# A change to a kernel

A Trainium2 kernel in raw Bass. Each change is traced through the code before it is run; then its result is given, and at the end why.

## The inputs

From the reference program:

~~~python
kernel_name = 'mk_conv_attn_hybrid_d2_conv_nchw128_r4_a0959e'
~~~

The reference program's inputs, by name, type and shape:

~~~text
x: float32 [32, 32, 16, 25]
L0_conv_A_learned: float32 [25, 25]
L0_conv_A_flat: float32 [25, 25]
L0_conv_A_intra: float32 [25, 25]
L0_conv_A_inter: float32 [25, 25]
L0_conv_Wgc: float32 [32, 32]
L0_conv_bn_gc: float32 [4, 32]
L0_conv_Wb1: float32 [8, 32]
L0_conv_bn_b1: float32 [4, 8]
L0_conv_Wt1: float32 [8, 8, 5]
L0_conv_bn_t1: float32 [4, 8]
L0_conv_Wb2: float32 [8, 32]
L0_conv_bn_b2: float32 [4, 8]
L0_conv_Wt2: float32 [8, 8, 5]
L0_conv_bn_t2: float32 [4, 8]
L0_conv_Wb3: float32 [8, 32]
L0_conv_bn_b3: float32 [4, 8]
L0_conv_bn_p3: float32 [4, 8]
L0_conv_Wb4: float32 [8, 32]
L0_conv_bn_b4: float32 [4, 8]
L1_attn_rotation_params: float32 [1024]
L1_attn_entangle_params: float32 [1024]
L1_attn_Wq: float32 [32, 32]
L1_attn_Wk: float32 [32, 32]
L1_attn_Wv: float32 [32, 32]
L1_ffn_W: float32 [32, 32]
L1_ffn_V: float32 [32, 32]
L1_ffn_gamma: float32 [32]
L1_ffn_beta: float32 [32]
~~~

## The kernel

This version passes the check below. Parts that the changes do not touch are left out, as marked.

~~~python
from contextlib import ExitStack
import numpy as np
import concourse.bass as bass
from concourse import mybir
F32 = mybir.dt.float32
BF16 = mybir.dt.bfloat16
I32 = mybir.dt.int32
ALU = mybir.AluOpType
ACT = mybir.ActivationFunctionType
B, C, T, V = 32, 32, 16, 25
N = T * V
NB = 4
G = B // NB
PAIRS = G // 2
P = NB * C
BR, CB, K = 4, C // 4, 5
CH = C // 2
TT, MT = 4, 100
# ... lines 19 to 27 stand in the diff
RB = 8
TWO_ONES = float(np.frombuffer(np.uint32(0x3F803F80).tobytes(), np.float32)[0])
MEET = (2.0 ** -18) ** 2
# ... lines 31 to 36 left out
MIX_AT = _place(0, ("center", P), ("mean", P), ("wT", P), ("w", P), ("vT", P), ("avg4", P))
# ... lines 38 to 43 left out
def build(nc, x_tok, x, consts, out):
    with ExitStack() as ctx:
        def sb(name, shape, dt=F32):
            return ctx.enter_context(nc.sbuf_tensor(name, shape, dt))
        def sem(name):
            return ctx.enter_context(nc.semaphore(name))
        cst = sb("cst", [P, ALL_W])
        def c_(name, rows=P):
            o, w = COLUMNS[name]
            return cst[0:rows, o:o + w]
# ... lines 54 to 56 left out
        arena = sb("arena", [P, 2 * PROB + N])
# ... lines 58 to 61 left out
        wsc = sb("wsc", [P, P])
        diag = sb("diag", [P, P])
        flag = sb("flag", [1, 1], I32)
        ps = ctx.enter_context(nc.psum_tensor("ps", [P, 8, 512], F32))
        sq = [sb(f"sq{h}", [P, N])[:, :] for h in range(2)]
# ... lines 67 to 69 left out
        def stack(n):
            w = B * N // 2
            return stacks[:, n * w:(n + 1) * w].bitcast(BF16).rearrange("p (b n) -> p b n", n=N)
        ka, kb, qa, qb = (stack(n) for n in range(4))
        cut = [0]
        def piece(width, dt=F32):
            a = arena[:, cut[0]:cut[0] + width]
            cut[0] += width
            return a if dt == F32 else a.bitcast(dt)
        xk = [piece(4 * P) for _ in range(2)]
        xt = [piece(N) for _ in range(2)]
        y0 = [piece(N) for _ in range(2)]
        y4 = [piece(N) for _ in range(2)]
        zp = [piece(N + 2 * PAD) for _ in range(2)]
        u = [[piece(N) for _ in range(2)] for _ in range(2)]
# ... lines 85 to 97 stand in the diff
        rden = arena[:, 2 * PROB:2 * PROB + N]
        psum = cst[0:MT, MIX_AT:MIX_AT + NB * N].rearrange("p (b n) -> p b n", b=NB)
        nrm, sq2 = sq
        rs2 = prep[:, 0:N]
        xl2 = stacks[:, 0:G * 2 * N].rearrange("p (g n) -> p g n", g=G)
        def xs(g):
            return xl2[:, bass.ds(g, 1), 0:N].rearrange("p o n -> p (o n)")
        at_y = B * N // 2
        yb = stacks[:, at_y:at_y + (L + 1) * COLS].rearrange("p (s g c) -> p s g c", s=L + 1, g=G)
        at_y += (L + 1) * COLS
        ys, yd = (stacks[:, at_y + n * COLS:at_y + (n + 1) * COLS].rearrange("p (g c) -> p g c", g=G)
                  for n in range(2))
        at_y += 2 * COLS
# ... lines 111 to 117 stand in the diff
        bn_ln, bn_r, bn_s, bn_ms, bn_h = (col(4 + 3 * n, 3) for n in range(5))
        bn_s2, bn_h2 = col(19, 3), col(22, 3)
# ... lines 120 to 133 stand in the diff
                             "k1_ready", "q1_ready", "rk_ready", "rq_ready", "seconds", "parts_ready", "v_done",
                             "v_ready", "e_done", "es_ready", "e_step", "e_ready"))
        (s_done, e1_done, p_ready, part_sum, psum_ready, sums_done, vb_ready, pv_done, rden_ready, nrm_ready,
         t1_ready) = (
            sem(n) for n in ("s_done", "e1_done", "p_ready", "part_sum", "psum_ready", "sums_done", "vb_ready",
                             "pv_done", "rden_ready", "nrm_ready", "t1_ready"))
        centered2, sq2_ready, var2_done, ln2_ready, rs2_ready, xl2_ready, wx_done, stat_ready = (
            sem(n) for n in ("centered2", "sq2_ready", "var2_done", "ln2_ready", "rs2_ready", "xl2_ready",
                             "wx_done", "stat_ready"))
        bn_c, bn_pe, bn_act, wsc_ready, start_ok, cmp_c, cmp_pe, flag_ok, y_final, add_a, add_b = (
            sem(n) for n in ("bn_c", "bn_pe", "bn_act", "wsc_ready", "start_ok", "cmp_c", "cmp_pe", "flag_ok",
                             "y_final", "add_a", "add_b"))
        pre = [sem("pre0"), sem("pre1")]
        y_ok = [sem("y_ok0"), sem("y_ok1")]
# ... lines 148 to 153 stand in the diff
        @block.sync
        def _(sp):
            sp.dma_start(cst[:, LATE_W:], consts[:, LATE_W:]).then_inc(early_in, 16)
            def load_tokens(g, par):
# ... lines 158 to 194 stand in the diff
                sp.wait_ge(v_mixed, 2 * i + 2)
# ... lines 196 to 209 stand in the diff
                    sp.wait_ge(added, i + 1)
                    sp.dma_start(out[bass.ds(g, 1)].rearrange("o p n -> p (o n)"), at(outs, g)).then_inc(out_done, 16)
            sp.wait_ge(out_done, 16 * G)
        @block.gpsimd
        def _(pool):
            fills = [(zp[h][:, o:o + PAD], 0.0) for h in range(2) for o in (0, PAD + N)]
            fills += [(t[64:96, :, :].rearrange("p b n -> p (b n)").bitcast(F32), v) for t, v in ((kb, 0.0), (qb, TWO_ONES))]
            for n, (t, v) in enumerate(fills):
                if n:
                    pool.wait_ge(zeroed, n)
# ... lines 220 to 243 stand in the diff
                pool.wait_ge(nrm_ready, g + 1)
                nc.gpsimd.tensor_tensor(at(t0, g), at(t0, g), nrm, ALU.add).then_inc(t1_ready, 1)
            pool.wait_ge(v_ready, G + CREDIT)
            for par in range(2):
                values(par, par)
            with pool.Fori(0, PAIRS - 1) as i:
# ... lines 250 to 252 left out
            for par in range(2):
                residual(G - 2 + par)
            pool.wait_ge(y_final, 1)
            with pool.Fori(0, PAIRS) as i:
                g = 2 * i + 1
                nc.gpsimd.tensor_tensor(
                    at(outs, g).rearrange("p (c s) -> p c s", s=L), at(t0, g).rearrange("p (c s) -> p c s", s=L),
                    yb[:, 1:L + 1, bass.ds(g, 1), :].rearrange("p s o c -> p c (o s)"), ALU.add).then_inc(add_b, 1)
        @block.scalar
        def _(act):
            act.dma_start(cst[:, 0:LATE_W], consts[:, 0:LATE_W]).then_inc(late_in, 16)
            nc.scalar.preload_act_table_set("natural_log_exp_and_others")
            act.wait_ge(early_in, 16)
            nc.scalar.activation(dd, c_("al", MT), ACT.Abs, accum_out=rowsum)
            nc.scalar.activation(t2, c_("alT", MT), ACT.Abs).then_inc(abs_done, 1)
            nc.scalar.activation(bn_ln, c_("bn_v"), ACT.Ln, bias=c_("eps")).then_inc(act_c, 1)
# ... lines 269 to 275 left out
            def y_relu(i):
                for par in range(2):
                    act.wait_ge(mixed, 2 * i + par + 1)
                    nc.scalar.activation(y4[par], ps[:, 2 * par + 1, 0:N], ACT.Relu, bias=bn_h2[:, S_GC:S_GC + 1],
                                         scale=bn_s2[:, S_GC:S_GC + 1]).then_inc(y_ready, 1)
            def branches(i):
                for par in range(2):
                    act.wait_ge(branched, 2 * i + par + 1)
                    for lo, hi, f in ((0, 96, ACT.Relu), (96, P, ACT.Identity)):
# ... lines 285 to 290 stand in the diff
                    act.wait_ge(ts_ready, g + 1)
                    nc.scalar.activation(at(t0, g), ts[par], ACT.Relu,
                                         bias=bn_h2[:, S_POST:S_POST + 1]).then_inc(t0_ready, 1)
            def squares(i):
                for par in range(2):
                    act.wait_ge(centered, 2 * i + par + 1)
                    nc.scalar.activation(sq[par], ps[:, 4 + 2 * par, 0:N], ACT.Square).then_inc(sq_ready, 1)
            def inverse_roots(i):
                for par in range(2):
                    act.wait_ge(var_done, 2 * i + par + 1)
                    nc.scalar.activation(rstd[par], ps[:, 5 + 2 * par, 0:N], ACT.Ln,
                                         bias=c_("eps")).then_inc(ln_ready, 1)
                for par in range(2):
                    act.wait_ge(ln_ready, 2 * i + par + 1)
                    nc.scalar.activation(rstd[par], rstd[par], ACT.Exp, scale=-0.5).then_inc(rstd_ready, 1)
            def kq_firsts(i):
# ... lines 307 to 313 stand in the diff
            def v_and_squares(i):
                for par in range(2):
                    g = 2 * i + par
# ... lines 317 to 323 stand in the diff
            with act.Fori(0, PAIRS - 1) as i:
                squares(i)
                y_relu(i + 1)
# ... lines 327 to 331 left out
            squares(PAIRS - 1)
            inverse_roots(PAIRS - 1)
            kq_firsts(PAIRS - 1)
# ... lines 335 to 340 left out
            def outer(g, par, u):
                act.wait_ge(e1_done, 8 * g + u + 1)
                p = prob[par][:, u // 2, 2 * (u % 2):2 * (u % 2) + 2, :]
                nc.scalar.activation(p, p, ACT.Exp).then_inc(p_ready, 1)
            def norm2(g, step):
                if step == 0:
                    act.wait_ge(centered2, g + 1)
                    nc.scalar.activation(sq2, ps[:, 6, 0:N], ACT.Square).then_inc(sq2_ready, 1)
                elif step == 1:
                    act.wait_ge(var2_done, g + 1)
                    nc.scalar.activation(rs2, ps[:, 7, 0:N], ACT.Ln, bias=c_("eps")).then_inc(ln2_ready, 1)
                else:
                    act.wait_ge(ln2_ready, g + 1)
                    nc.scalar.activation(rs2, rs2, ACT.Exp, scale=-0.5).then_inc(rs2_ready, 1)
            def weights(g, par):
                first = isinstance(g, int)
# ... lines 357 to 373 stand in the diff
                    weights(2 * i + par, par)
            outer(G - 1, 1, 7)
            for g in (G - 2, G - 1):
                for step in range(3):
                    norm2(g, step)
            act.wait_ge(bn_c, 4)
            nc.scalar.activation(lnv, vv, ACT.Ln, bias=c_("eps")).then_inc(bn_act, 1)
            act.wait_ge(bn_act, 1)
            nc.scalar.activation(rsv, lnv, ACT.Exp, scale=-0.5).then_inc(bn_act, 1)
            nc.scalar.preload_act_table_set("sigmoid_and_others")
# ... lines 384 to 403 stand in the diff
            def link(ins, s=dve_c, c=count):
                c[0] += 1
                ins.then_inc(s, 1)
                dve.wait_ge(s, c[0])
            dve.wait_ge(early_in, 16)
# ... lines 409 to 411 left out
            link(nc.vector.tensor_scalar(dd, c_("ident", MT)[:, 0:MT], dcol, None, ALU.mult))
            link(nc.vector.tensor_tensor(bn_s, bn_r, c_("bn_g"), ALU.mult))
            link(nc.vector.tensor_tensor(bn_ms, bn_s, c_("bn_m"), ALU.mult))
# ... lines 415 to 429 left out
            def y_copy(i):
                for par in range(2):
                    dve.wait_ge(v_mixed, 2 * i + par + 1)
                    nc.vector.tensor_copy(y0[par], ps[:, 2 * par, 0:N]).then_inc(y0_ready, 1)
            def tap_inputs(i):
                for par in range(2):
                    g = 2 * i + par
                    z = zp[par]
                    dve.wait_ge(zp_ready, g + 1)
# ... lines 439 to 450 stand in the diff
                    nc.vector.scalar_tensor_tensor(out=ts[par], in0=ps[:, 2 * par + 1, 0:N],
                                                   scalar=bn_s2[:, S_POST:S_POST + 1], in1=xt[par],
                                                   op0=ALU.mult, op1=ALU.add).then_inc(ts_ready, 1)
            def norm(i):
# ... lines 455 to 461 stand in the diff
                for par in range(2):
                    g = 2 * i + par
                    dve.wait_ge(k1_ready, g + 1)
                    nc.vector.tensor_tensor(rk[par], ps[:, 4 + 2 * par, 0:N], kp[par][:, 0, :],
                                            ALU.subtract).then_inc(rk_ready, 1)
                    dve.wait_ge(q1_ready, g + 1)
                    nc.vector.tensor_tensor(rq[par], ps[:, 5 + 2 * par, 0:N], qp[par][:, 0, :],
                                            ALU.subtract).then_inc(rq_ready, 1)
            def parts(i):
                for par in range(2):
# ... lines 472 to 475 left out
                    for n, (r, p) in enumerate(((rk, kp), (rq, qp))):
                        dve.wait_ge(seconds, 2 * g + n + 1)
                        nc.vector.tensor_tensor(p[par][:, 2, :], r[par], p[par][:, 1, :],
                                                ALU.subtract).then_inc(parts_ready, 1)
            dve.wait_ge(x_in, 32)
# ... lines 481 to 483 left out
            with dve.Fori(0, PAIRS - 1) as i:
# ... lines 485 to 488 left out
                dve.wait_ge(x_in, 32 * i + 64)
# ... lines 490 to 493 left out
            parts(PAIRS - 1)
            def add_tiles(g, par, u):
                p = prob[par][:, u // 2, :, :]
                dst = psum[:, u // 2, :]
                n = 12 * g + 3 * (u // 2)
                dve.wait_ge(p_ready, 8 * g + u + 1)
                if u % 2 == 0:
                    nc.vector.tensor_tensor(dst, p[:, 0, :], p[:, 1, :], ALU.add).then_inc(part_sum, 1)
                else:
                    for k in (2, 3):
                        dve.wait_ge(part_sum, n + k - 1)
                        nc.vector.tensor_tensor(dst, dst, p[:, k, :], ALU.add).then_inc(part_sum, 1)
            def reciprocals(g, first=False):
                dve.wait_ge(sums_done, g + 1)
                if not first:
                    dve.wait_ge(nrm_ready, g)
                nc.vector.reciprocal(rden, ps[:, 5, 0:N]).then_inc(rden_ready, 1)
            def quotient(g, first=False):
                dve.wait_ge(pv_done, g + 1)
                dve.wait_ge(rden_ready, g + 1)
                if not first:
                    dve.wait_ge(t1_ready, g)
                nc.vector.tensor_tensor(nrm, ps[:, 4, 0:N], rden, ALU.mult).then_inc(nrm_ready, 1)
            def norm2(g):
                dve.wait_ge(rs2_ready, g + 1)
                nc.vector.tensor_tensor(xs(g).rearrange("p (s c) -> p s c", s=L),
                                        ps[:, 6, 0:N].rearrange("p (c s) -> p s c", s=L),
                                        rs2.rearrange("p (c s) -> p s c", s=L), ALU.mult).then_inc(xl2_ready, 1)
            def stats(g):
                dve.wait_ge(wx_done, g + 1)
                nc.vector.bn_stats(at(stat, g), ps[:, 7, 0:N]).then_inc(stat_ready, 1)
            def attend(g, par, products, norms):
                if products:
                    dve.wait_ge(sums_done, g)
                for u in range(8):
                    if u == 7 and norms:
                        stats(g - 2)
# ... lines 531 to 550 stand in the diff
            dve.wait_ge(stat_ready, G + CREDIT1)
            blink(nc.vector.bn_aggr(mv, stat[:, :, :].rearrange("p g s -> p (g s)")))
            blink(nc.vector.tensor_tensor(m2, mv[:, 0:1], mv[:, 0:1], ALU.mult))
            nc.vector.tensor_copy(mm[:, 0:1], mv[:, 0:1])
            blink(nc.vector.tensor_tensor(mm[:, 1:2], mv[:, 1:2], m2, ALU.add))
            dve.wait_ge(bn_pe, 1)
            nc.vector.tensor_copy(tot, ps[:, 5, 0:2]).then_inc(cmp_c, 1)
            dve.wait_ge(cmp_c, 1)
            nc.vector.tensor_tensor(m2, tot[:, 0:1], tot[:, 0:1], ALU.mult).then_inc(cmp_c, 1)
            dve.wait_ge(cmp_c, 2)
            blink(nc.vector.tensor_tensor(vv, tot[:, 1:2], m2, ALU.subtract))
            dve.wait_ge(bn_act, 2)
            blink(nc.vector.tensor_tensor(scl, rsv, c_("gamma"), ALU.mult))
            blink(nc.vector.tensor_scalar(diag[:, :], c_("ident"), scl, None, ALU.mult))
            blink(nc.vector.tensor_tensor(msc, tot[:, 0:1], scl, ALU.mult))
            blink(nc.vector.tensor_tensor(shf, c_("beta"), msc, ALU.subtract))
            nc.vector.memset(yb[:, 0, :, :], 0.0).then_inc(start_ok, 1)
            dve.wait_ge(bn_pe, 2)
            nc.vector.tensor_copy(wsc[:, :], ps[:, 6, 0:P]).then_inc(wsc_ready, 1)
            def chain(base):
                for h in range(2):
                    dve.wait_ge(y_ok[h], base + CREDIT)
# ... lines 573 to 584 stand in the diff
            nc.vector.tensor_scalar(yd, ys, MEET, None, ALU.is_le, ALU.add, accum_out=okc).then_inc(cmp_c, 1)
            dve.wait_ge(cmp_pe, 1)
            nc.vector.tensor_scalar(flag[0:1, 0:1], ps[0:1, 7, 0:1], float(P * COLS), None,
                                    ALU.not_equal).then_inc(flag_ok, 1)
# ... lines 589 to 597 stand in the diff
                nc.vector.tensor_tensor(
                    at(outs, g).rearrange("p (c s) -> p c s", s=L), at(t0, g).rearrange("p (c s) -> p c s", s=L),
                    yb[:, 1:L + 1, bass.ds(g, 1), :].rearrange("p s o c -> p c (o s)"), ALU.add).then_inc(add_a, 1)
# ... lines 601 to 609 stand in the diff
            pe.wait_ge(dve_c, 9)
            mm_(ps[0:MT, 2, 0:MT], c_("intraT", MT), ia, start=True, stop=True).then_inc(pe_c, 1)
            mm_(ps[0:MT, 3, 0:MT], c_("interT", MT), ia, start=True, stop=True).then_inc(pe_c, 1)
            pe.wait_ge(dve_c, 10)
            mm_(ps[0:MT, 0, 0:MT], c_("flatT", MT), t2, start=True, stop=True).then_inc(pe_c, 1)
            pe.wait_ge(late_in, 16)
            mm_(ps[:, 6, 0:P], c_("rotT"), c_("wqT"), start=True, stop=True).then_inc(pe_c, 1)
            mm_(ps[:, 7, 0:P], c_("entT"), c_("wkT"), start=True, stop=True).then_inc(pe_c, 1)
            pe.wait_ge(prep_done, 1)
            def mix_v(i):
                pe.wait_ge(x_tok_in, 32 * i + 32)
                for par in range(2):
                    if not isinstance(i, int):
                        pe.wait_ge(zp_ready, 2 * i + par - 1)
                    for tt in range(TT):
                        for h in range(2):
                            o = P * tt + NB * CH * h
                            last = mm_(ps[NB * CH * h:NB * CH * (h + 1), 2 * par, MT * tt:MT * tt + MT],
                                       xk[par][0:MT, o:o + NB * CH], mlo[:, h, :], start=True, stop=True,
                                       skip_group_check=True)
                    last.then_inc(v_mixed, 1)
            def mix_c(i):
                for par in range(2):
                    pe.wait_ge(y0_ready, 2 * i + par + 1)
                    if not isinstance(i, int):
                        pe.wait_ge(ts_ready, 2 * i + par - 1)
                    mm_(ps[:, 2 * par + 1, 0:N], c_("mix"), y0[par], start=True, stop=True).then_inc(mixed, 1)
            def branches(i):
                for par in range(2):
                    pe.wait_ge(y_ready, 2 * i + par + 1)
# ... lines 640 to 650 stand in the diff
                for par in range(2):
                    g = 2 * i + par
                    pe.wait_ge(t0_ready, g + 1)
                    pe.wait_ge(v_ready, g + 1)
                    mm_(ps[:, 4 + 2 * par, 0:N], c_("center"), at(t0, g), start=True, stop=True).then_inc(centered, 1)
            def variance(i):
                for par in range(2):
                    g = 2 * i + par
                    pe.wait_ge(sq_ready, g + 1)
                    pe.wait_ge(es_ready, g + 1)
                    mm_(ps[:, 5 + 2 * par, 0:N], c_("mean"), sq[par], start=True, stop=True).then_inc(var_done, 1)
            def project_kq(i):
                for par in range(2):
                    pe.wait_ge(xl_ready, 2 * i + par + 1)
                    mm_(ps[:, 4 + 2 * par, 0:N], aq[:, 1, :], xl[par], start=True, stop=True)
                    mm_(ps[:, 5 + 2 * par, 0:N], aq[:, 0, :], xl[par], start=True, stop=True).then_inc(kq_done, 1)
            def project_v(i):
                for par in range(2):
                    g = 2 * i + par
                    pe.wait_ge(rk_ready, g + 1)
                    for tt in range(TT):
                        last = mm_(ps[0:MT, 4 + 2 * par, P * tt:P * tt + P], xl[par][:, MT * tt:MT * tt + MT],
                                   c_("wvT"), start=True, stop=True, skip_group_check=True)
# ... lines 674 to 680 stand in the diff
            mix_c(0)
            branches(0)
            taps(0)
            with pe.Fori(0, PAIRS - 1) as i:
# ... lines 685 to 696 left out
            pe.wait_ge(one_rows, 16)
            pe.wait_ge(v_ready, G + CREDIT)
            pe.wait_ge(es_ready, G + CREDIT)
            def scores(g, u):
                if u >= 2 or not isinstance(g, int) or g > 0:
                    pe.wait_ge(e1_done, 8 * g + u - 1)
                for k in range(2):
                    o = MT * (2 * (u % 2) + k)
                    dst = ps[0:MT, 2 * (u % 2) + k, 0:N]
                    for kk, qq, rows, first in ((ka, qa, P, True), (kb, qb, 96, False)):
                        last = mm_(dst, kk[0:rows, bass.ds(NB * g + u // 2, 1), o:o + MT].rearrange("p o n -> p (o n)"),
                                   qq[0:rows, bass.ds(NB * g + u // 2, 1), :].rearrange("p o n -> p (o n)"),
                                   start=first, stop=not first)
                last.then_inc(s_done, 1)
            def sums(g, first):
                pe.wait_ge(part_sum, 12 * g + 12)
                if not first:
                    pe.wait_ge(rden_ready, g)
                for b in range(NB):
                    last = mm_(ps[C * b:C * b + C, 5, 0:N], c_("ones", MT), psum[:, b, :], start=True, stop=True,
# ... lines 717 to 722 stand in the diff
                        pe.wait_ge(nrm_ready, g)
                for b in range(NB):
                    last = mm_(ps[C * b:C * b + C, 4, 0:N], vb[:, par, P * k + C * b:P * k + C * b + C],
                               prob[par][:, b, k, :], start=(k == 0), stop=(k == TT - 1), skip_group_check=True)
                if k == TT - 1:
                    last.then_inc(pv_done, 1)
            def center2(g):
                pe.wait_ge(t1_ready, g + 1)
                pe.wait_ge(xl2_ready, g + 1)
                mm_(ps[:, 6, 0:N], c_("center"), at(t0, g), start=True, stop=True).then_inc(centered2, 1)
            def variance2(g):
                pe.wait_ge(sq2_ready, g + 1)
                pe.wait_ge(stat_ready, g + 1)
                mm_(ps[:, 7, 0:N], c_("mean"), sq2, start=True, stop=True).then_inc(var2_done, 1)
            def wx(g):
                pe.wait_ge(xl2_ready, g + 1 + CREDIT1)
                mm_(ps[:, 7, 0:N], c_("wT"), xs(g), start=True, stop=True).then_inc(wx_done, 1)
# ... lines 740 to 799 stand in the diff
    for k in range(n):
        m[k * r:k * r + r, k * c:k * c + c] = a
    return m
def _constants(i):
# ... lines 804 to 816 left out
    for j, name in enumerate(("bn_b1", "bn_b2", "bn_b3", "bn_b4")):
        bn[:, C * j:C * j + C, 1] = np.tile(i["L0_conv_" + name], (1, NB))
# ... lines 819 to 881 left out
~~~

## The check

Each version is built for the chip and then run in the instruction-level simulator with its race detector on. The run must end, and the outputs must be finite and agree with the reference within bounds. A version can fail by a data race, a semaphore race, a deadlock, NaN or inf, wrong values, a read of memory that it has not written, or a refusal by the build. The simulator fills memory that was never written with NaN and refuses most reads of bytes that still belong to an earlier tile.

## Change 1, to the kernel above

~~~diff
--- before.py
+++ after.py
@@ -19,9 +19,10 @@
 OUTER = (-2, -1, 1, 2)
 PAD = 4 * V
 BN_EPS = LN_EPS = 1e-5
-L = 16
+L = 10
 NC = N // L
-W = 10
+UNROLL = 5
+BANKS = (0, 1, 2, 3, 1)
 COLS = G * NC
 HALF = COLS // 2
 PROB = NB * TT * N
@@ -85,13 +86,15 @@
         mx, ts = y0, y4
         assert cut[0] <= PROB
         cut[0] = PROB
+        rstd = [piece(N) for _ in range(2)]
         xl = [piece(N) for _ in range(2)]
-        rstd = [piece(N) for _ in range(2)]
+        kp, qp = ([piece(3 * N // 2, BF16).rearrange("p (s n) -> p s n", n=N) for _ in range(2)]
+                  for _ in range(2))
         rk = [piece(N) for _ in range(2)]
         rq = [piece(N) for _ in range(2)]
-        kp, qp, ep = ([piece(3 * N // 2, BF16).rearrange("p (s n) -> p s n", n=N) for _ in range(2)]
-                      for _ in range(3))
-        sqk, sqq, es, er = sq, rstd, xl, rk
+        es = piece(N)
+        ep = piece(3 * N // 2, BF16).rearrange("p (s n) -> p s n", n=N)
+        sqk, sqq = sq, rstd
         assert cut[0] <= 2 * PROB + N
         prob = [arena[0:MT, h * PROB:(h + 1) * PROB].rearrange("p (b k n) -> p b k n", b=NB, k=TT)
                 for h in range(2)]
@@ -111,7 +114,7 @@
         outs = stacks[:, at_y:at_y + G * N].rearrange("p (g n) -> p g n", n=N)
         dk = nc.dram_tensor("dk", [G, 3, P, N], BF16, kind="Internal").ap()
         dq = nc.dram_tensor("dq", [G, 3, P, N], BF16, kind="Internal").ap()
-        de = nc.dram_tensor("de", [G, 2 * NB * RB, N], BF16, kind="Internal").ap()
+        de = nc.dram_tensor("de", [PAIRS, P, N], BF16, kind="Internal").ap()
         def col(n, w=1, rows=P):
             return small[0:rows, n:n + w]
         rowsum, dmax, dln, dcol = (col(n, 1, MT) for n in range(4))
@@ -120,14 +123,16 @@
         mv, mm, tot, m2, vv, lnv, rsv, scl, msc, shf, okc = (
             col(25, 2), col(27, 2), col(29, 2), *(col(n) for n in range(31, 39)))
         S_GC, S_Z, S_POST = 0, 1, 2
-        early_in, late_in, x_tok_in, x_in, one_rows, stack_in, out_done = (
-            sem(n) for n in ("early_in", "late_in", "x_tok_in", "x_in", "one_rows", "stack_in", "out_done"))
-        scratch_in = [sem("scratch_in0"), sem("scratch_in1")]
+        early_in, late_in, x_tok_in, x_in, one_rows, stack_in, e_rows_in, e_stored, out_done = (
+            sem(n) for n in ("early_in", "late_in", "x_tok_in", "x_in", "one_rows", "stack_in", "e_rows_in",
+                             "e_stored", "out_done"))
+        kq_stored = [sem("kq_stored0"), sem("kq_stored1")]
         zeroed, abs_done, dve_c, act_c, pe_c, prep_done = (
             sem(n) for n in ("zeroed", "abs_done", "dve_c", "act_c", "pe_c", "prep_done"))
-        v_mixed, y0_ready, mixed, y_ready, branched, zp_ready, mx_ready, u_ready, tapped, ts_ready, t0_ready = (
+        (v_mixed, y0_ready, mixed, y_ready, branched, zp_ready, mx_ready, u_ready, u_act, pooled, tapped, ts_ready,
+         t0_ready) = (
             sem(n) for n in ("v_mixed", "y0_ready", "mixed", "y_ready", "branched", "zp_ready", "mx_ready",
-                             "u_ready", "tapped", "ts_ready", "t0_ready"))
+                             "u_ready", "u_act", "pooled", "tapped", "ts_ready", "t0_ready"))
         (centered, sq_ready, var_done, ln_ready, rstd_ready, xl_ready, kq_done, k1_ready, q1_ready, rk_ready,
          rq_ready, seconds, parts_ready, v_done, v_ready, e_done, es_ready, e_step, e_ready) = (
             sem(n) for n in ("centered", "sq_ready", "var_done", "ln_ready", "rstd_ready", "xl_ready", "kq_done",
@@ -148,6 +153,10 @@
         CREDIT = 2
         CREDIT1 = 1
         CREDIT_DMA = 16
+        ACT_TAPS = (2, 3)
+        def tap_input(par, j, k):
+            o = PAD + V * OUTER[k] * (j + 1)
+            return u[par][j][C * k:C * k + C, :], zp[par][C * j:C * j + C, o:o + N]
         def at(t, g):
             return t[:, bass.ds(g, 1), :].rearrange("p o n -> p (o n)")
         block = ctx.enter_context(nc.Block())
@@ -158,37 +167,41 @@
                 sp.dma_start(xk[par][0:MT, :], x_tok[g]).then_inc(x_tok_in, 16)
             def load(g, par):
                 sp.dma_start(xt[par], x[g]).then_inc(x_in, 16)
-            def store_parts(i):
+            def block_in(dst, first, rows, src, g, done):
+                sp.dma_start(dst[first:first + rows, bass.ds(NB * g, NB), :], src).then_inc(done, 16)
+            def stack(i):
+                later = not isinstance(i, int) or i > 0
                 for par in range(2):
                     g = 2 * i + par
                     sp.wait_ge(parts_ready, 2 * g + 2)
                     for scratch, parts in ((dk, kp), (dq, qp)):
                         sp.dma_start(scratch[bass.ds(g, 1)].rearrange("o s p n -> p (o s) n"),
-                                     parts[par]).then_inc(scratch_in[par], 16)
-                    sp.wait_ge(e_ready, g + 1 + CREDIT)
-                    sp.dma_start(de[bass.ds(g, 1)].rearrange("o p n -> p (o n)"),
-                                 ep[par][0:2 * NB * RB, 2, :]).then_inc(scratch_in[par], 16)
-            def block_in(dst, first, rows, src, g):
-                sp.dma_start(dst[first:first + rows, bass.ds(NB * g, NB), :], src).then_inc(stack_in, 16)
-            def load_stacks(i):
-                for par in range(2):
-                    g = 2 * i + par
-                    if par or not isinstance(i, int) or i > 0:
-                        sp.wait_ge(stack_in, 16 * 14 * g)
-                    sp.wait_ge(scratch_in[par], 48 * i + 48 + CREDIT_DMA)
+                                     parts[par]).then_inc(kq_stored[par], 16)
+                for par in range(2):
+                    g = 2 * i + par
+                    if par or later:
+                        sp.wait_ge(stack_in, 16 * 12 * g)
+                    sp.wait_ge(kq_stored[par], 32 * i + 32 + CREDIT_DMA)
                     for dst, scratch, parts in ((ka, dk, (0, 0, 1, 1)), (qa, dq, (0, 1, 0, 1)),
                                                 (kb, dk, (0, 2)), (qb, dq, (2, 0))):
                         for j, s in enumerate(parts):
                             block_in(dst, C * j, C,
-                                     scratch[bass.ds(g, 1), s].rearrange("o (b c) n -> c (o b) n", b=NB), g)
-                    rows = de[bass.ds(g, 1)].rearrange("o (h b r) n -> h r (o b) n", h=2, b=NB)
-                    block_in(kb, 2 * C, 3, rows[0, 0:3], g)
-                    block_in(qb, 2 * C + 3, 3, rows[1, 0:3], g)
+                                     scratch[bass.ds(g, 1), s].rearrange("o (b c) n -> c (o b) n", b=NB), g, stack_in)
+                sp.wait_ge(e_ready, i + 1 + CREDIT1)
+                sp.dma_start(de[bass.ds(i, 1)].rearrange("o p n -> p (o n)"), ep[:, 2, :]).then_inc(e_stored, 16)
+                if later:
+                    sp.wait_ge(e_rows_in, 16 * 4 * i)
+                sp.wait_ge(e_stored, 16 * i + 16 + CREDIT_DMA)
+                rows = de[bass.ds(i, 1)].rearrange("o (g h b r) n -> g h r (o b) n", g=2, h=2, b=NB)
+                for par in range(2):
+                    block_in(kb, 2 * C, 3, rows[par, 0, 0:3], 2 * i + par, e_rows_in)
+                    block_in(qb, 2 * C + 3, 3, rows[par, 1, 0:3], 2 * i + par, e_rows_in)
             for par in range(2):
                 load_tokens(par, par)
             for par in range(2):
                 load(par, par)
-                sp.sem_inc(scratch_in[par], CREDIT_DMA)
+                sp.sem_inc(kq_stored[par], CREDIT_DMA)
+            sp.sem_inc(e_stored, CREDIT_DMA)
             sp.wait_ge(zeroed, 6)
             sp.dma_start(kb[67:70, :, :], qb[64:67, :, :]).then_inc(one_rows, 16)
             for i in range(PAIRS - 1):
@@ -196,14 +209,12 @@
                 for par in range(2):
                     load_tokens(2 * i + 2 + par, par)
                 if i >= 2:
-                    store_parts(i - 2)
-                    load_stacks(i - 2)
+                    stack(i - 2)
                 sp.wait_ge(ts_ready, 2 * i + 2)
                 for par in range(2):
                     load(2 * i + 2 + par, par)
             with sp.Fori(PAIRS - 3, PAIRS) as i:
-                store_parts(i)
-                load_stacks(i)
+                stack(i)
             with sp.Fori(0, PAIRS) as i:
                 for par, added in ((0, add_a), (1, add_b)):
                     g = 2 * i + par
@@ -220,24 +231,17 @@
                 nc.gpsimd.memset(t, v).then_inc(zeroed, 1)
             pool.wait_ge(zeroed, len(fills))
             pool.wait_ge(early_in, 16)
-            rows = 2 * NB * RB
             with pool.Fori(0, PAIRS) as i:
-                for par in range(2):
-                    g = 2 * i + par
-                    a, b, f = (ep[par][0:rows, s, :] for s in range(3))
-                    square, rest = es[par][0:rows], er[par][0:rows]
-                    pool.wait_ge(es_ready, g + 1 + CREDIT)
-                    pool.wait_ge(scratch_in[par], 48 * i + CREDIT_DMA)
-                    nc.gpsimd.tensor_tensor(a, square, c_("not_first", rows).to_broadcast([rows, N]),
-                                            ALU.mult).then_inc(e_step, 1)
-                    pool.wait_ge(e_step, 3 * g + 1)
-                    pool.wait_ge(parts_ready, 2 * g + 2)
-                    nc.gpsimd.tensor_tensor(rest, square, a, ALU.add).then_inc(e_step, 1)
-                    pool.wait_ge(e_step, 3 * g + 2)
-                    nc.gpsimd.tensor_tensor(b, rest, c_("third", rows).to_broadcast([rows, N]),
-                                            ALU.mult).then_inc(e_step, 1)
-                    pool.wait_ge(e_step, 3 * g + 3)
-                    nc.gpsimd.tensor_tensor(f, rest, b, ALU.add).then_inc(e_ready, 1)
+                a, b, f = (ep[:, s, :] for s in range(3))
+                pool.wait_ge(es_ready, 2 * i + 2 + CREDIT)
+                pool.wait_ge(e_stored, 16 * i + CREDIT_DMA)
+                nc.gpsimd.tensor_tensor(a, es, c_("not_first").to_broadcast([P, N]), ALU.mult).then_inc(e_step, 1)
+                pool.wait_ge(e_step, 3 * i + 1)
+                nc.gpsimd.tensor_tensor(es, es, a, ALU.add).then_inc(e_step, 1)
+                pool.wait_ge(e_step, 3 * i + 2)
+                nc.gpsimd.tensor_tensor(b, es, c_("third").to_broadcast([P, N]), ALU.mult).then_inc(e_step, 1)
+                pool.wait_ge(e_step, 3 * i + 3)
+                nc.gpsimd.tensor_tensor(f, es, b, ALU.add).then_inc(e_ready, 1)
             def values(g, par):
                 nc.gpsimd.tensor_copy(vb[:, par, :], at(vst, g)).then_inc(vb_ready, 1)
             def residual(g):
@@ -285,6 +289,11 @@
                         last = nc.scalar.activation(zp[par][lo:hi, PAD:PAD + N], ps[lo:hi, 2 * par, 0:N], f,
                                                     bias=bn_h2[lo:hi, S_Z:S_Z + 1], scale=bn_s2[lo:hi, S_Z:S_Z + 1])
                     last.then_inc(zp_ready, 1)
+                for par in range(2):
+                    act.wait_ge(zp_ready, 2 * i + par + 1)
+                    for k in ACT_TAPS:
+                        last = nc.scalar.copy(*tap_input(par, 1, k))
+                    last.then_inc(u_act, 1)
             def t_relu(i):
                 for par in range(2):
                     g = 2 * i + par
@@ -307,7 +316,7 @@
                 for par in range(2):
                     g = 2 * i + par
                     act.wait_ge(kq_done, g + 1)
-                    act.wait_ge(scratch_in[par], 48 * i + CREDIT_DMA)
+                    act.wait_ge(kq_stored[par], 32 * i + CREDIT_DMA)
                     for parts, s, n, ready in ((kp, sqk, 4, k1_ready), (qp, sqq, 5, q1_ready)):
                         nc.scalar.copy(parts[par][:, 0, :], ps[:, n + 2 * par, 0:N])
                         nc.scalar.activation(s[par], ps[:, n + 2 * par, 0:N], ACT.Square).then_inc(ready, 1)
@@ -317,7 +326,9 @@
                     act.wait_ge(v_done, g + 1)
                     nc.scalar.copy(at(vst, g), ps[0:MT, 4 + 2 * par, :]).then_inc(v_ready, 1)
                     act.wait_ge(e_done, g + 1)
-                    nc.scalar.copy(es[par][0:2 * NB * RB], ps[0:2 * NB * RB, 5 + 2 * par, 0:N]).then_inc(es_ready, 1)
+                    act.wait_ge(e_ready, i + 1)
+                    lo, hi = 2 * C * par, 2 * C * (par + 1)
+                    nc.scalar.copy(es[lo:hi], ps[lo:hi, 5 + 2 * par, 0:N]).then_inc(es_ready, 1)
             y_relu(0)
             branches(0)
             t_relu(0)
@@ -357,17 +368,19 @@
                 if not first:
                     act.wait_ge(pv_done, g - 1)
                 for u in range(8):
+                    if first and g == 1 and u == 2:
+                        for h in range(2):
+                            act.wait_ge(kq_stored[h], 32 * PAIRS + CREDIT_DMA)
+                    if first and g == 1 and u == 6:
+                        act.wait_ge(e_stored, 16 * PAIRS + CREDIT_DMA)
                     inner(g, par, u)
                     if u:
                         outer(g, par, u - 1)
                     elif not first or g:
                         outer(g - 1, 1 - par, 7)
-                    if not first and u in (3, 5, 6):
-                        norm2(g - 2, (3, 5, 6).index(u))
+                    if not first and u in (1, 4, 5):
+                        norm2(g - 2, (1, 4, 5).index(u))
             weights(0, 0)
-            act.wait_ge(e_ready, G + CREDIT)
-            for par in range(2):
-                act.wait_ge(scratch_in[par], 48 * PAIRS + CREDIT_DMA)
             weights(1, 1)
             with act.Fori(1, PAIRS) as i:
                 for par in range(2):
@@ -384,20 +397,20 @@
             act.wait_ge(wsc_ready, 1)
             act.wait_ge(bn_c, 8)
             def steps(base, count):
-                with act.Fori(0, count // 2) as i:
-                    for par in range(2):
-                        s = 2 * i + par
+                with act.Fori(0, count // UNROLL) as i:
+                    for k, bank in enumerate(BANKS):
+                        s = UNROLL * i + k
                         for h in range(2):
                             act.wait_ge(pre[h], base + s + 1)
                             nc.scalar.activation(
                                 yb[:, bass.ds(s + 1, 1), 4 * h:4 * h + 4, :].rearrange("p o g c -> p (o g c)"),
-                                ps[:, 2 * h + par, 0:HALF], ACT.Sigmoid, bias=shf).then_inc(y_ok[h], 1)
-            steps(0, L)
-            steps(L, W)
+                                ps[:, 4 * h + bank, 0:HALF], ACT.Sigmoid, bias=shf).then_inc(y_ok[h], 1)
+            for sweep in range(2):
+                steps(L * sweep, L)
             act.wait_ge(flag_ok, 1)
             with act.If(act.value_load(flag[0:1, 0:1], min_val=0, max_val=1) != 0):
                 with act.Fori(0, NC - 1) as k:
-                    steps(L + W + L * k, L)
+                    steps(2 * L + L * k, L)
         @block.vector
         def _(dve):
             count = [0]
@@ -439,12 +452,13 @@
                     nc.vector.tensor_tensor(mx[par][64:96, :], z[64:96, PAD - V:PAD - V + N],
                                             z[64:96, PAD + V:PAD + V + N], ALU.max).then_inc(mx_ready, 1)
                     for j in range(2):
-                        for k, d in enumerate(OUTER):
-                            o = PAD + V * d * (j + 1)
-                            nc.vector.tensor_copy(u[par][j][C * k:C * k + C, :], z[C * j:C * j + C, o:o + N])
+                        for k in range(len(OUTER)):
+                            if j == 0 or k not in ACT_TAPS:
+                                last = nc.vector.tensor_copy(*tap_input(par, j, k))
+                        last.then_inc(u_ready, 1)
                     dve.wait_ge(mx_ready, g + 1)
                     mid = z[64:96, PAD:PAD + N]
-                    nc.vector.tensor_tensor(mid, mid, mx[par][64:96, :], ALU.max).then_inc(u_ready, 1)
+                    nc.vector.tensor_tensor(mid, mid, mx[par][64:96, :], ALU.max).then_inc(pooled, 1)
             def add_x(i):
                 for par in range(2):
                     dve.wait_ge(tapped, 2 * i + par + 1)
@@ -455,7 +469,6 @@
                 for par in range(2):
                     g = 2 * i + par
                     dve.wait_ge(rstd_ready, g + 1)
-                    dve.wait_ge(e_ready, g + 1)
                     nc.vector.tensor_tensor(xl[par], ps[:, 4 + 2 * par, 0:N], rstd[par],
                                             ALU.mult).then_inc(xl_ready, 1)
             def rests(i):
@@ -531,20 +544,21 @@
                     add_tiles(g, par, u)
                     if products and u == 1:
                         reciprocals(g - 1, first=not norms)
-                    if products and u == 5:
+                    if products and u == 4:
                         quotient(g - 1, first=not norms)
-                    if norms and u == 6:
+                    if norms and u == 5:
                         norm2(g - 2)
             attend(0, 0, False, False)
             attend(1, 1, True, False)
             with dve.Fori(1, PAIRS) as i:
                 for par in range(2):
                     attend(2 * i + par, par, True, True)
+            norm2(G - 2)
             reciprocals(G - 1)
             quotient(G - 1)
-            for g in (G - 2, G - 1):
-                norm2(g)
-                stats(g)
+            stats(G - 2)
+            norm2(G - 1)
+            stats(G - 1)
             bc = [0]
             def blink(ins):
                 link(ins, bn_c, bc)
@@ -573,12 +587,12 @@
                 nc.vector.tensor_copy(yb[:, 0, :, 1:NC], yb[:, L, :, 0:NC - 1]).then_inc(start_ok, 1)
             for h in range(2):
                 dve.wait_ge(y_ok[h], L + CREDIT)
-            nc.vector.tensor_copy(ys, yb[:, W, :, :]).then_inc(cmp_c, 1)
+            nc.vector.tensor_copy(ys, yb[:, L, :, :]).then_inc(cmp_c, 1)
             chain(L)
             for h in range(2):
-                dve.wait_ge(y_ok[h], L + W + CREDIT)
+                dve.wait_ge(y_ok[h], 2 * L + CREDIT)
             dve.wait_ge(cmp_c, 3)
-            nc.vector.tensor_tensor(yd, yb[:, W, :, :], ys, ALU.subtract).then_inc(cmp_c, 1)
+            nc.vector.tensor_tensor(yd, yb[:, L, :, :], ys, ALU.subtract).then_inc(cmp_c, 1)
             dve.wait_ge(cmp_c, 4)
             nc.vector.tensor_tensor(ys, yd, yd, ALU.mult).then_inc(cmp_c, 1)
             dve.wait_ge(cmp_c, 5)
@@ -589,9 +603,9 @@
             dve.wait_ge(flag_ok, 1)
             with dve.If(dve.value_load(flag[0:1, 0:1], min_val=0, max_val=1) != 0):
                 with dve.Fori(0, NC - 1) as k:
-                    chain(L + W + L * k)
+                    chain(2 * L + L * k)
                 for h in range(2):
-                    dve.wait_ge(y_ok[h], L + W + L * (NC - 1) + CREDIT)
+                    dve.wait_ge(y_ok[h], 2 * L + L * (NC - 1) + CREDIT)
             dve.sem_inc(y_final, 1)
             with dve.Fori(0, PAIRS) as i:
                 g = 2 * i
@@ -601,9 +615,9 @@
         @block.tensor
         def _(pe):
             mm_ = nc.tensor.matmul
-            for s in (v_ready, es_ready, e_ready, *y_ok):
+            for s in (v_ready, es_ready, *y_ok):
                 pe.sem_inc(s, CREDIT)
-            for s in (xl2_ready, stat_ready):
+            for s in (e_ready, xl2_ready, stat_ready):
                 pe.sem_inc(s, CREDIT1)
             pe.wait_ge(dve_c, 2)
             mm_(ps[0:MT, 2, 0:MT], t2, dd, start=True, stop=True).then_inc(pe_c, 1)
@@ -640,11 +654,14 @@
                     mm_(ps[:, 2 * par, 0:N], c_("branch"), y4[par], start=True, stop=True).then_inc(branched, 1)
             def taps(i):
                 for par in range(2):
-                    pe.wait_ge(u_ready, 2 * i + par + 1)
                     o = COLUMNS["taps"][0]
                     for j in range(2):
+                        pe.wait_ge(u_ready, 2 * (2 * i + par) + j + 1)
+                        if j:
+                            pe.wait_ge(u_act, 2 * i + par + 1)
                         mm_(ps[:, 2 * par + 1, 0:N], cst[:, o + P * j:o + P * j + P], u[par][j],
                             start=(j == 0), stop=False)
+                    pe.wait_ge(pooled, 2 * i + par + 1)
                     mm_(ps[:, 2 * par + 1, 0:N], c_("middle"), zp[par][:, PAD:PAD + N],
                         start=False, stop=True).then_inc(tapped, 1)
             def center(i):
@@ -674,7 +691,8 @@
                     last.then_inc(v_done, 1)
                     pe.wait_ge(rq_ready, g + 1)
                     for n, s in enumerate((sqk, sqq)):
-                        last = mm_(ps[C * n:C * n + C, 5 + 2 * par, 0:N], c_("sel"), s[par], start=True, stop=True,
+                        o = 2 * C * par + C * n
+                        last = mm_(ps[o:o + C, 5 + 2 * par, 0:N], c_("sel"), s[par], start=True, stop=True,
                                    skip_group_check=True)
                     last.then_inc(e_done, 1)
             mix_v(0)
@@ -717,6 +735,8 @@
                                skip_group_check=True)
                 last.then_inc(sums_done, 1)
             def products(g, par, k, first):
+                if k in (0, 2):
+                    pe.wait_ge(p_ready, 8 * g + 7 + k // 2)
                 if k == 0:
                     pe.wait_ge(vb_ready, g + 1)
                     if not first:
@@ -740,60 +760,66 @@
             def attend(g, par, prods, norms):
                 for u in range(8):
                     scores(g, u)
-                    if prods and u == 1:
+                    if norms and u == 0:
+                        center2(g - 2)
+                    if prods and 1 <= u < 5:
+                        products(g - 1, 1 - par, u - 1, first=not norms)
+                    if prods and u == 2:
                         sums(g - 1, first=not norms)
-                    if prods and 2 <= u < 6:
-                        products(g - 1, 1 - par, u - 2, first=not norms)
-                    if norms and u == 1:
-                        center2(g - 2)
-                    if norms and u == 4:
+                    if norms and u == 3:
                         variance2(g - 2)
                     if norms and u == 7:
                         wx(g - 2)
             for g in range(2):
-                pe.wait_ge(stack_in, 16 * 14 * (g + 1))
+                pe.wait_ge(stack_in, 16 * 12 * (g + 1))
+                pe.wait_ge(e_rows_in, 16 * 4)
                 attend(g, g, g > 0, False)
             with pe.Fori(1, PAIRS) as i:
-                for par in range(2):
-                    g = 2 * i + par
-                    pe.wait_ge(stack_in, 16 * 14 * (g + 1))
+                pe.wait_ge(e_rows_in, 16 * 4 * i + 16 * 4)
+                for par in range(2):
+                    g = 2 * i + par
+                    pe.wait_ge(stack_in, 16 * 12 * (g + 1))
                     attend(g, par, True, True)
-            sums(G - 1, False)
+            center2(G - 2)
             for k in range(TT):
                 products(G - 1, 1, k, False)
-            for g in (G - 2, G - 1):
-                center2(g)
-                variance2(g)
-                wx(g)
+                if k == 1:
+                    variance2(G - 2)
+                if k == 2:
+                    sums(G - 1, False)
+            wx(G - 2)
+            center2(G - 1)
+            variance2(G - 1)
+            wx(G - 1)
             pe.wait_ge(bn_c, 3)
             mm_(ps[:, 5, 0:2], c_("avg4"), mm, start=True, stop=True).then_inc(bn_pe, 1)
             pe.wait_ge(bn_c, 6)
             mm_(ps[:, 6, 0:P], c_("w"), diag[:, :], start=True, stop=True).then_inc(bn_pe, 1)
             pe.wait_ge(wsc_ready, 1)
             def steps(base, sweep, count):
-                with pe.Fori(0, count // 2) as i:
-                    for par in range(2):
-                        s = 2 * i + par
-                        if par == 0:
+                with pe.Fori(0, count // UNROLL) as i:
+                    for k, bank in enumerate(BANKS):
+                        s = UNROLL * i + k
+                        if k == 0:
                             pe.wait_ge(start_ok, sweep + 1)
                         for h in range(2):
                             pe.wait_ge(y_ok[h], base + s + 1)
-                            mm_(ps[:, 2 * h + par, 0:HALF], wsc[:, :],
+                            mm_(ps[:, 4 * h + bank, 0:HALF], wsc[:, :],
                                 xl2[:, 4 * h:4 * h + 4, bass.ds(NC * s, NC)],
                                 start=True, stop=False)
                         for h in range(2):
                             pe.wait_ge(y_ok[h], base + s + CREDIT)
-                            mm_(ps[:, 2 * h + par, 0:HALF], c_("vT"),
+                            mm_(ps[:, 4 * h + bank, 0:HALF], c_("vT"),
                                 yb[:, bass.ds(s, 1), 4 * h:4 * h + 4, :].rearrange("p o g c -> p (o g c)"),
                                 start=False, stop=True).then_inc(pre[h], 1)
-            steps(0, 0, L)
-            steps(L, 1, W)
+            for sweep in range(2):
+                steps(L * sweep, sweep, L)
             pe.wait_ge(cmp_c, 6)
             mm_(ps[0:1, 7, 0:1], okc, c_("ones")[:, 0:1], start=True, stop=True).then_inc(cmp_pe, 1)
             pe.wait_ge(flag_ok, 1)
             with pe.If(pe.value_load(flag[0:1, 0:1], min_val=0, max_val=1) != 0):
                 with pe.Fori(0, NC - 1) as k:
-                    steps(L + W + L * k, k + 2, L)
+                    steps(2 * L + L * k, k + 2, L)
 def _blocks(a, n):
     r, c = a.shape
     m = np.zeros((n * r, n * c), a.dtype)
~~~

### Trace

1. Hunks in order.
- Constants: `L` 16→10, `W` gone, `UNROLL`, `BANKS`.
- Arena: pieces reordered, one `es`, one `ep`, `er` gone.
- `de` becomes `[PAIRS, P, N]`.
- Semaphores: `kq_stored`, `e_stored`, `e_rows_in`, `u_act`, `pooled`; `tap_input` helper.
- SP: `stack(i)` merges store and load.
- Pool: e-terms once per pair on 128 rows.
- ACT: two taps taken over; `es` halves; waits moved inside `weights`; step banks.
- DVE: taps split, norm wait dropped, quotient/norm2/stats moved, sweep uses `L`.
- PE: credits, tap waits, `sel` partitions, `p_ready` waits, reordered attention, step banks.

2. Sizes. B=32, NB=4, so G=8, PAIRS=4, P=128, N=400, NC=40, COLS=320, HALF=160. In `stacks`, `yb` starts at 6400, takes 3520, `ys`/`yd` take 640, `outs` 3200: end 13760. Four stacks of 6400 span 25600, so the views stay inside.

3. Step banks. Does a prefill overwrite a bank still being read? Step s waits `y_ok[h] >= base + s + 1`; with credit 2 that means steps up to s-2 are read. Only step s-1 may be in ACT, and the sequence 0,1,2,3,1,0 never repeats a bank in a row. Step 4 reuses bank 1 of step 1, already read. Halves use banks 0-3 and 4-7. The `cmp_pe` matmul into bank 7 follows `cmp_c` 6, itself behind all of both sweeps. Closed by the `y_ok` wait. Loops run 2 trips of 5: s=0..4, 5..9.

4. Sweep comparison. `ys` copies `yb[:, L]` after sweep 0; `yd` subtracts after `2 * L + CREDIT`. ACT's write of `yb[:, 10]` in sweep 1 needs `start_ok` 2, raised by the DVE copy after the `ys` copy. Fallback bases 2L + Lk match on the three engines.

5. Taps. `u_ready` now rises twice per g; PE waits `2 * (2 * i + par) + j + 1`: 1 and 2 for g=0, 15 and 16 for g=7. ACT writes `u[par][1]` rows 64:128, DVE rows 0:64. ACT's overwrite for the next pair follows `zp_ready`, behind `branched`, which PE issues after the earlier taps matmuls and after `mixed`; `y_ready` carries the chain through `ts_ready`. The in-place maximum on `z[64:96]` touches rows no tap reads (j=0,1 read rows 0:64). Closed.

6. E values. PE writes `o = 2 * C * par + C * n`: 0, 32, 64, 96, column positions that the Trainium skill allows. ACT copies 0:64 and 64:128 on matching partitions. `de` splits 2·2·4·8 = 128 rows. `c_("not_first")` and `c_("third")` are now read on 128 rows; the lines that fill them are left out.

7. E counts. ACT for pair i waits `e_ready >= i + 1`, credit 1, so i pool trips are done before `es` is rewritten. Pool waits `es_ready >= 2 * i + 4`, both halves. It waits `e_stored >= 16 * i + 16`: trip 0 needs the credit, trip 3 needs 64, stores 0 to 2. SP's store waits `e_ready >= i + 2`, then `e_stored >= 16 * i + 32`, 80 on the last trip. `stack_in` gets 12 per group, `e_rows_in` 4 per pair, and both producers and PE use these counts. No stall appears.

8. Arena, offsets from PROB (PROB = 6400): `rstd` 0-800, `xl` 800-1600, `kp` 1600-2800, `qp` 2800-4000, `rk` 4000-4800, `rq` 4800-5600, `es` 5600-6000, `ep` 6000-6600. The assertion permits 6800. Slices of `ep` are 200 words each: s=0 6000-6200, s=1 6200-6400, s=2 6400-6600. `prob[1]` covers 0-6400 and `rden = arena[:, 2 * PROB:2 * PROB + N]` covers 6400-6800. So `ep[:, 2, :]`, the stored slice, lies wholly inside `rden` on all 128 partitions.

9. Which waits guard the reuse? The old code had ACT wait for `e_ready` and all of `scratch_in` before `weights(1, 1)`. Now ACT, g=1, waits `kq_stored` at u=2 and `e_stored, 16 * PAIRS + CREDIT_DMA` (80) only at u=6. For `prob[1]` that fits: u=0,1 fill 0-1600, u=2,3 1600-3200, u=4,5 3200-4800, u=6,7 4800-6400; `es` and the first two `ep` slices begin at 5600. Those ACT writes close.

10. `rden` has another writer: DVE, `nc.vector.reciprocal(rden, ps[:, 5, 0:N])`. Its first trip is `reciprocals(0, first=True)` in `attend(1, 1, True, False)` at u=1. Is it behind the last `e_stored`? DVE has passed `add_tiles(1, 1, 1)`, `p_ready >= 10`, that is ACT's `outer(1, 1, 1)`, issued at ACT u=2, after the `kq_stored` waits but four tiles before the `e_stored` wait. It also waits `sums_done >= 1`.

11. Does `sums_done` carry the order? PE raises it in `attend(1)` at u=2, after `scores(1, 2)` (`e1_done >= 9`), products 0 and 1 of group 0 (`p_ready >= 7`, `vb_ready >= 1`) and `part_sum >= 12`. `vb_ready` comes from Pool after its e loop, so the pool's last write of `f` is issued earlier, and that side is covered by Pool's own queue at least. The DMA that reads `f` is not: Pool's last e wait is 64, stores 0-2. PE has waited `e_rows_in >= 64`, the first pair only, and `stack_in >= 384`.

12. Could SP's other signals cover store 3? In `stack(3)`, the k/q stores are issued first; `kq_stored` reaching 144 says nothing of the later `sp.dma_start(de[...], ep[:, 2, :])`, which follows 24 block loads and their `stack_in` waits. Being a new name, `e_stored` occurs only in the diff: SP, Pool and ACT at u=6. `e_rows_in` from pair 3 is awaited only in PE's loop at i=3. So DVE's first write of `rden` and SP's last read of `ep[:, 2, :]` have no path between them. The Trainium skill's DMA page states that the ordering available is the completion semaphore, and none is awaited here.

13. Other orders: `norm2`, `center2`, `variance2` still alternate through `xl2_ready` and `stat_ready` with credit 1, and the tail does `norm2(6)`, `stats(6)`, `norm2(7)`, `stats(7)` consistently on PE and DVE. No cycle found.

14. Forecast: the unordered pair at words 6400-6600, the DVE reciprocal of group 0 against the last e-store DMA, is the fault. It exists on every schedule as a missing order and should be named by the race detector before any value is compared. If the DMA lags, the e rows of pair 3 would also be corrupted. The hidden constants rank below it.

Verdict before the run: it fails with a data race (chance of passing: 5 in 100).

### Result

The version failed with a data race.

~~~text
RaceCondition: Single-core race (core 0)
READ(arena) without proper synchronization with prior op WRITE(arena) which is DVE instruction #166, but this READ is only synchronized with DVE instructions through #150. The current op is SDMA packets on HWDGE queue of SP (qSPDynamicHW) engines 0,1,2,3,4,5,6,7,8,9,10,11,12,13,14,15 (#145 on engine 0).
Prior Instruction I-1574 : DVE Reciprocal wait:S[sums_done]>=1 out=[dt.float32@arena_set+12800:[[13200, 128], [1, 400]]] in=[dt.float32@ps_set+2560:[[4096, 128], [1, 400]]]  update:S[rden_ready]++1
Current Instruction I-358 :  SP DMACopy out=[dt.bfloat16@de_set:R[SP_tmp_356][[400, 128], [1, 400]], R64[SP_bcreg1_lo:SP_bcreg1_hi]] in=[dt.bfloat16@arena_set+25600:[[26400, 128], [1, 400]], R64[SP_bcreg1_lo:SP_bcreg1_hi]] queue=qSPDynamicHW mode=Copy oob_is_err=True cce_op=AluOpType.bypass single_packet=False ant_dge_precooked=True  update:S[e_stored]+=16
~~~

## Trying a fix

Steps 8 and 10 to 12 found this. DVE instruction #166, I-1574, writes `rden` at +12800 floats; SP's I-358 reads `ep[:, 2, :]` at +25600 bfloat16 elements, the same bytes. DVE must await all stores through `e_stored` before its first reciprocal.

~~~diff
--- before.py
+++ after.py
@@ -519,5 +519,7 @@
             def reciprocals(g, first=False):
                 dve.wait_ge(sums_done, g + 1)
-                if not first:
+                if first:
+                    dve.wait_ge(e_stored, 16 * PAIRS + CREDIT_DMA)
+                else:
                     dve.wait_ge(nrm_ready, g)
                 nc.vector.reciprocal(rden, ps[:, 5, 0:N]).then_inc(rden_ready, 1)
~~~

The wait for 80 counts the credit of 16 and all four stores, so the reciprocal follows the last read of `ep`. `stack(3)` waits on nothing from attention, so no cycle should arise, and later reciprocals follow in DVE order. The printed reuse of `prob[1]` is covered by ACT's waits. What remains is a fault in later phases that this race hid, or in the left-out constants; the printed counts there look consistent. Chance of passing: 80 in 100.

The patched version passed the check.

The run confirms the missing order and that waiting for 80 creates no deadlock; the patched version was not run on a chip. The patch cures the fault with one wait and keeps the change. It gives up the overlap of DVE's first reciprocal, and the DVE work behind it, with the last e store. PE could instead await `e_stored` before `sums(0)`, which would hold its later matmuls too.

## Why change 1 failed

The rule is from the Trainium skill's DMA page, that the ordering available is the completion semaphore: what orders the e store before DVE's reciprocal here is a path from its full completion increment. Before the change, ACT awaited `scratch_in` at `48 * PAIRS + CREDIT_DMA` ahead of `weights(1, 1)`, so the tiles that led DVE to `rden` came after every store. A chip could be harmed (not run): the simulator already placed the write before the read, so reciprocals could be stored as e rows.

The trace in hindsight. Steps 8 and 10 to 12 decided the case and hold: the place inside `rden`, and the lack of any path from the fourth store to DVE. The patched version's pass bears them out.

Step 5 leans on PE loop lines left out for the order of taps and branches; step 6 leaves the 128-row constants open and says so; step 9 relies on `inner`, which is not printed. The patched version keeps those lines, so its pass settles them for this check only. The trace named no second fault, and none showed.

To carry over. When a change moves a completion wait later on one engine because its own writes start later, check every other engine that writes the bytes the DMA still reads, here DVE's `rden` over the last slice of `ep`, for a path from that DMA's full count.
